# A change to a kernel

A Trainium2 kernel in Tile. Each change is traced through the code before it is run; then its result is given, and at the end why.

## The inputs

From the reference program:

~~~python
kernel_name = 'mk_gnn_resnorm_d1_gnn_r8_718a2d'
~~~

The reference program's inputs, by name, type and shape:

~~~text
x: float32 [6250, 64]
src: int32 [206250]
dst: int32 [206250]
edge_attr_64: float32 [206250, 64]
L0_gnn_Wq: float32 [3, 64, 64]
L0_gnn_bq: float32 [3, 64]
L0_gnn_Wk: float32 [3, 64, 64]
L0_gnn_bk: float32 [3, 64]
L0_gnn_Wv: float32 [3, 64, 64]
L0_gnn_bv: float32 [3, 64]
L0_gnn_We: float32 [3, 64, 64]
L0_gnn_Ws: float32 [3, 64, 64]
L0_gnn_bs: float32 [3, 64]
L0_gnn_ln_gamma: float32 [2, 64]
L0_gnn_ln_beta: float32 [2, 64]
~~~

## The kernel

This version passes the check below. Parts that the changes do not touch are left out, as marked.

~~~python
from contextlib import ExitStack
import concourse.bass as bass
import concourse.tile as tile
from concourse import mybir
from concourse.bass import ds
from concourse.masks import make_identity
from concourse._compat import with_exitstack
F32 = mybir.dt.float32
I32 = mybir.dt.int32
BF16 = mybir.dt.bfloat16
FP16 = mybir.dt.float16
F32R = mybir.dt.float32r
# ... lines 13 to 16 left out
P = 128
D = 64
L = 3
T = 4
CH = T * P
# ... lines 22 to 25 left out
W = 32
BITS = 5
FAR = 2.0**100
GS = 4
LB = 4
TC = 6
CE = TC * P
HT = TC // 2
# ... lines 34 to 68 left out
):
# ... lines 70 to 79 left out
    psum = ctx.enter_context(tc.tile_pool(name="psum", bufs=2, space=bass.MemoryType.PSUM))
    def ps(tag):
        return psum.tile([P, 512], F32, tag=tag, name=f"ps_{tag}")
# ... lines 83 to 100 left out
    pw = ps("a")
# ... lines 102 to 121 left out
    with tc.tile_pool(name="plan", bufs=1) as plan:
        NK = -(-NC // P)
        rows = plan.tile([P, NK, CH], I32, name="rows")
        first = plan.tile([P, NK], F32, name="first")
        last = plan.tile([P, NK], F32, name="last")
        nc.vector.memset(first, NONE)
        nc.vector.memset(last, -1.0)
        for k in range(NK):
            n = min(P, NC - k * P)
            nc.sync.dma_start(rows[:n, k, :], dst[k * P : k * P + n, :])
            nc.vector.tensor_reduce(first[:n, k : k + 1], rows[:n, k, :], AX.X, ALU.min)
            nc.vector.tensor_reduce(last[:n, k : k + 1], rows[:n, k, :], AX.X, ALU.max)
        nc.vector.tensor_scalar(first, first, -float(P), None, ALU.add)
# ... lines 135 to 142 left out
        p_lo, p_hi = ps("a"), ps("s")
        for k in range(NK):
            has = plan.tile([P, NB], F32, tag="has", bufs=2, name="has")
            nc.vector.tensor_scalar(has, base, first[:, k : k + 1], None, ALU.is_gt)
            nc.vector.scalar_tensor_tensor(has, base, last[:, k : k + 1], has, ALU.is_le, ALU.mult)
# ... lines 148 to 162 left out
        upto = plan.tile([NB, NB], F32, name="upto")
        nc.gpsimd.memset(upto, 1.0)
        nc.gpsimd.affine_select(
            out=upto, in_=upto, compare_op=ALU.is_ge, fill=0.0, base=0, pattern=[[1, NB]], channel_multiplier=-1
        )
        p_end, p_first = ps("p"), ps("g")
        nc.tensor.matmul(p_end[:, :NB], spread[:, 1, :], upto, start=True, stop=True)
# ... lines 170 to 218 left out
    for layer in range(L):
        table = dram.tile([NB * P, 2 * D], F32, name=f"table{layer}")
        with tc.tile_pool(name=f"node{layer}", bufs=2) as work:
            for g, n in groups:
                pt = ps("a")
# ... lines 224 to 227 left out
                pq = ps("s")
# ... lines 229 to 231 left out
                pe = ps("p")
# ... lines 233 to 235 left out
                for j in range(0, n, 2):
                    m = min(2, n - j)
                    pk = ps("g").rearrange("p (j c) -> p j c", j=2)
# ... lines 239 to 253 left out
        with tc.tile_pool(name=f"ahead{layer}", bufs=1) as ahead, tc.tile_pool(name=f"edge{layer}", bufs=2) as work:
            def load(pipe, iv):
                c = nc.values_load(
# ... lines 257 to 260 left out
                    skip_runtime_bounds_check_because="pairs of a block run from its first chunk to its last",
                )
                feat = pipe.intermediate_tile([P, T, 3 * D], F32, name="feat")
                to = pipe.intermediate_tile([P, CH], I32, name="to")
# ... lines 265 to 273 left out
                nc.sync.dma_start(to, dst[ds(c, 1), :].to_broadcast([P, CH]))
                nc.sync.dma_start(feat[:, :, 2 * D :], ea[ds(c, 1)].rearrange("o (t p) d -> p (o t) d", p=P))
                return feat, to, idx
            def attend(pipe, iv, loaded):
                feat, to, _ = loaded
                b = nc.values_load(
# ... lines 280 to 283 left out
                    skip_runtime_bounds_check_because="a count of blocks before the last",
# ... lines 285 to 288 left out
                nc.scalar.copy(q, qq[:, ds(b * P, P)])
                pt = ps("a")
# ... lines 291 to 293 left out
                nc.scalar.copy(featT, pt)
                p_s = ps("s")
                nc.tensor.matmul(p_s, q, featT, start=True, stop=True)
                score = work.tile([P, CH], F32, name="score")
                nc.vector.tensor_scalar(score, to, cur[:, 0:1], -BIG, ALU.not_equal, ALU.mult)
# ... lines 299 to 316 left out
                p_t = ps("p")
# ... lines 318 to 321 left out
                p_g = ps("g")
                for t in range(T):
                    vals = feat[:, t, :].rearrange("p (a d) -> p a d", d=D)[:, 0:3:2, :]
                    nc.tensor.matmul(
                        p_g[:, :P], probT[:, t * P : (t + 1) * P], vals, start=(t == 0), stop=(t == T - 1)
                    )
                nc.vector.scalar_tensor_tensor(
                    acc[:, ds(b * P, P)], acc[:, ds(b * P, P)], keep, p_g[:, :P], ALU.mult, ALU.add
# ... lines 330 to 333 left out
        with tc.tile_pool(name=f"post{layer}", bufs=2) as work:
# ... lines 335 to 337 left out
            for g, n in groups:
# ... lines 339 to 345 left out
                pt = ps("a")
# ... lines 347 to 349 left out
                nc.scalar.copy(wT[:, : n * P], pt[:, : n * P])
                po = ps("g")
# ... lines 352 to 364 left out
    with tc.tile_pool(name="end", bufs=1) as work:
# ... lines 366 to 403 left out
):
# ... lines 405 to 407 left out
    tiles = dst.shape[0] * T
    NT = (tiles - 1) // (LB * TC)
    REST = tiles - NT * LB * TC
    assert NT > LEAD[0] and REST <= TC
    NC = NT * LB + 1
    NK = -(-NC // P)
    R = P + 2
# ... lines 415 to 426 left out
    def size(k):
        return TC if k < NT else REST
# ... lines 429 to 432 left out
    feats = ctx.enter_context(tc.tile_pool(name="feats", bufs=FB))
    tos = ctx.enter_context(tc.tile_pool(name="tos", bufs=2))
    turns = ctx.enter_context(tc.tile_pool(name="turns", bufs=1))
    ahead = ctx.enter_context(tc.tile_pool(name="ahead", bufs=3))
    work = ctx.enter_context(tc.tile_pool(name="work", bufs=2))
# ... lines 438 to 441 left out
    sorts = early.enter_context(tc.tile_pool(name="sorts", bufs=2))
    psum = [early.enter_context(tc.tile_pool(name="psum0", bufs=1, space=bass.MemoryType.PSUM))]
    stock = [early.enter_context(tc.tile_pool(name="picks0", bufs=2))]
    bank_of = {"node": "g", "s0": "s", "s1": "s", "w0": "p", "w1": "p"}
    def ps(use):
        tag = bank_of.get(use, use)
        wide = 2 if len(psum) > 1 and tag == "x" else 1
        return psum[-1].tile(
            [P, wide * 512], F32, tag=tag, name=f"ps_{tag}", bufs={"a": 2, "x": 2}.get(tag, 1)
        )
# ... lines 452 to 456 left out
    def placed(layer, k):
        return k < NT and (layer > 0 or k >= U0)
    def picked(layer, k):
        if not placed(layer, k) or k < LEAD[layer]:
# ... lines 461 to 463 left out
    eaP = dram.tile([NT, P, LB * TC * D], F32, name="eaP")
# ... lines 465 to 468 left out
    HEAD = U0 * LB * TC
    src_a = const.tile([P, HEAD], I32, name="src_a")
    nc.sync.dma_start(src_a, src[:, :HEAD])
    src_b = const.tile([P, tiles], I32, name="src_b")
    loaded = {}
    filled = {}
    def fetch(layer, k):
        c0, m = batches[k]
        feat = feats.tile([P, LB * TC * 2 * D], F32, name="feat")
        if layer or placed(layer, k):
            half = feat[:, LB * TC * D :]
            if layer and placed(layer, k):
# ... lines 481 to 486 left out
        if not placed(layer, k):
# ... lines 488 to 501 left out
        feat = loaded[layer, k]
# ... lines 503 to 511 left out
    def indices(layer, k, c):
        i = (k * LB + c) * TC
# ... lines 514 to 521 left out
        pending.extend((layer, k, c) for c in range(batches[k][1]))
    def release(layer, upto, copy=nc.vector.tensor_copy):
        while pending and pending[0][0] == layer and pending[0][1] * LB + pending[0][2] < upto:
# ... lines 525 to 527 left out
            gate = gates.tile([P, TC], I32, name="gate")
            copy(gate[:, :n], index[:, i : i + n])
# ... lines 530 to 542 left out
    rows = [start[:, k * CE : (k + 1) * CE].bitcast(I32) for k in range(NK)]
    nc.vector.memset(rows[NK - 1], N)
    for k in range(NK):
# ... lines 546 to 548 left out
        nc.sync.dma_start(rows[k][:whole, :], dst[e0 : e0 + whole * CE].rearrange("(c e) -> c e", e=CE))
        if whole < n:
            e0 += whole * CE
            nc.sync.dma_start(
                rows[k][whole:n, : REST * P], dst[e0 : e0 + REST * P].rearrange("(c e) -> c e", e=REST * P)
# ... lines 554 to 580 left out
    places = dram.tile([NC, BITS + 1, CE], BF16, name="places")
# ... lines 582 to 586 left out
    tables = [dram.tile([(NB + 1) * P, R], F32, name=f"part{h}") for h in range(2)]
# ... lines 588 to 590 left out
    def locate(k, m):
        half = HE // 2
        for i in range(4):
# ... lines 594 to 596 left out
            bits = room[:, half : half + (BITS + 1) * half // 2].bitcast(BF16)
            bits = bits.rearrange("p (b e) -> p b e", b=BITS + 1)
            nc.vector.memset(bits[:m, BITS, :], 1.0)
            for b in reversed(range(BITS)):
                here = start[:, at] if b == BITS - 1 else place
# ... lines 602 to 608 left out
    bit = const.tile([P, BITS + 1], F32, name="bit")
    for b in (6, 5) + tuple(reversed(range(BITS))):
        h = bit[:, min(b, BITS) : min(b, BITS) + 1]
        nc.vector.tensor_scalar(h, own, 2.0**b, None, ALU.is_ge)
        nc.vector.scalar_tensor_tensor(own, h, -(2.0**b), own, ALU.mult, ALU.add)
    nc.vector.tensor_reduce(bit[:, BITS:], bit[:, :BITS], AX.X, ALU.add)
    nc.vector.tensor_scalar(bit[:, BITS:], bit[:, BITS:], -1.0, None, ALU.mult)
    nc.vector.tensor_scalar(bit[:, :BITS], bit[:, :BITS], 2.0, -1.0, ALU.mult, ALU.add)
    code = nodes.tile([P, GS * P], F32, name="qs", bufs=1)[:, : 2 * P]
    nc.vector.memset(code, 0.0)
    for j in range(LB):
        strip = slice(j * W, (j + 1) * W)
        for at in (j * (BITS + 1), P + j * W):
            nc.vector.tensor_copy(code[strip, at : at + BITS + 1], bit[strip, :])
    pc = ps("a")
    nc.tensor.transpose(pc[: LB * (BITS + 1), :P], code[:, : LB * (BITS + 1)], ident)
    nc.tensor.transpose(pc[:, P : 2 * P], code[:, P:], ident)
    codeT = const.tile([LB * (BITS + 1), P], BF16, name="codeT")
    nc.vector.tensor_scalar(codeT, pc[: LB * (BITS + 1), :P], FAR, None, ALU.mult)
# ... lines 628 to 633 left out
    for k in range(NK):
        n = min(P, NC - k * P)
        nc.vector.tensor_reduce(span[:n, k, 0:1], rows[k][:n, :], AX.X, ALU.min)
        nc.vector.tensor_reduce(span[:n, k, 1:2], rows[k][:n, :], AX.X, ALU.max)
# ... lines 638 to 644 left out
    def mask_out(k):
        n = min(P, NC - k * P)
        nc.vector.tensor_scalar(
            start[:n, k * CE : (k + 1) * CE], rows[k][:n], float(N), span[:n, k, 0:1], ALU.min, ALU.subtract
        )
    eq = const.tile([D, L, P], F32, name="eq")
    be = const.tile([P, L], F32, name="be")
    def widen(i):
        pw = ps("a")
# ... lines 654 to 674 left out
    def judge():
        for _ in range(3):
            yield
        first, last = ends[:, :, 0], ends[:, :, 1]
# ... lines 679 to 687 left out
        nc.vector.tensor_tensor(odd[:, 0, :], limit, first, ALU.is_gt)
# ... lines 689 to 694 left out
        nc.vector.tensor_tensor(odd[:, 1, :], first, limit, ALU.is_gt)
        nc.vector.tensor_tensor(odd[:, 0, :], odd[:, 0, :], odd[:, 1, :], ALU.max)
        yield
        nc.vector.scalar_tensor_tensor(odd[:, 1, :], last, -float(W), first, ALU.add, ALU.is_ge)
        nc.vector.tensor_tensor(odd[:, 0, :], odd[:, 0, :], odd[:, 1, :], ALU.max)
        yield
        nc.vector.scalar_tensor_tensor(
            odd[:, 1, : NC - 2], first[:, : NC - 2], float(W), first[:, 2:], ALU.add, ALU.is_gt
# ... lines 703 to 709 left out
    ROW_ONE, ROW_P, ROW_H, ROW_K = BITS, BITS + 1, BITS + 2, BITS + 3
# ... lines 711 to 719 left out
    odd = const.tile([P, GC * TC], BF16, name="odd")
    kbs = const.tile([P, NT, NP, LB], mybir.dt.uint8, name="kbs")
    four = const.tile([P, KB], F32, name="four")
    shift = const.tile([P, TC, 2], F32, name="shift")
    stamps = [const.tile([P, LB * TC, W], BF16, name=f"stamp{i}") for i in range(2)]
    def tools():
# ... lines 726 to 736 left out
        nc.vector.memset(odd.rearrange("p (c j s) -> p c j s", j=2, s=TC)[:, :, 1], 1.0)
# ... lines 738 to 744 left out
        at = [ident[:, i::W] for i in range(ROW_K + 1)]
# ... lines 746 to 757 left out
    def mark(g):
        c0 = g * GC
        m = min(GC, NT * LB - c0)
        n = m * TC
        H = 2 * m
        k, r0 = c0 // P, c0 % P
        S = src_b[:, c0 * TC : c0 * TC + n]
        misc = sorts.tile([P, ROWS, GC * TC], BF16, name="misc")[:, :, :n]
        pos = sorts.tile([P, GC * TC], F32, name="pos")[:, :n]
        room = sorts.tile([P, NW + 2, GC * TC], F32, name="spare", bufs=1)
# ... lines 768 to 772 left out
        flags = sorts.tile([P, 4, GC * TC], BF16, name="flags", bufs=1)
        adds = flags.rearrange("p r (i h) -> p r i h", i=HT)[:, :, :, :H]
        sofar = small.tile([1, NW, 2 * GC], F32, name="sofar", bufs=1)[:, :, :H]
        by = "p (h i) -> p h i"
# ... lines 777 to 790 left out
        total = ps("a")[0:1, : CELLS * H].rearrange("o (q h) -> o q h", q=CELLS)
# ... lines 792 to 809 left out
        for i in range(HT):
            before = ps("a")[:, : CELLS * H].rearrange("p (q h) -> p q h", q=CELLS)
# ... lines 812 to 834 left out
        pa = ps("a")
# ... lines 836 to 845 left out
        nc.scalar.copy(wide, el)
# ... lines 847 to 851 left out
        nc.scalar.copy(whole[0], S)
        nc.vector.copy_predicated(whole[0], wide.bitcast(I32), whole[1])
        nc.vector.tensor_scalar(whole[1], whole[0], P - 1, None, ALU.bitwise_and)
        nc.scalar.copy(misc[:, ROW_P - 1], whole[1])
# ... lines 856 to 859 left out
        nc.scalar.copy(misc[:, ROW_H - 1], other[0])
        nc.vector.tensor_scalar(other[1], whole[0], shift_by, KB - 1, ALU.logical_shift_right, ALU.bitwise_and)
        nc.scalar.copy(misc[:, ROW_K - 1], other[1])
        yield
        pn = ps("a")
        w0 = r0 // W * W
        wide = min(W, NC - k * P - w0)
        place = pn[:, : TC * wide].rearrange("p (t c) -> p c t", t=TC)[:, r0 - w0 : r0 - w0 + m]
        for t in range(TC):
# ... lines 869 to 874 left out
        nc.vector.tensor_copy(v.rearrange("p (c t) -> p c t", t=TC), place)
        for b in reversed(range(BITS)):
# ... lines 877 to 906 left out
    class Move:
# ... lines 908 to 913 left out
        def impress(self):
            misc, self.pos = marks[self.c0 // GC]
            self.at = (self.c0 % GC) * TC
            spots = slice(self.at, self.at + LB * TC)
            nc.scalar.copy(self.stamp[:, :, :BITS], misc[:, :BITS, spots].rearrange("p r c -> p c r"))
            nc.scalar.copy(
                self.stamp[:, :, ROW_P : ROW_K + 1], misc[:, BITS:, spots].rearrange("p r c -> p c r")
            )
        def row(self, h, i, t):
            for c in range(2 * i, 2 * i + 2):
                hit = sorts.tile([P, HE], BF16, name="hit", bufs=12)
                at = self.at + c * TC + h * HT + t
                nc.vector.tensor_scalar(hit, ruler, self.pos[:, at : at + 1], None, ALU.is_equal)
                self.hits[h, c, t] = hit
        def products(self, h, i, t):
            if not t:
                self.px = ps("x")
                if i:
                    self.pm = ps("m")
            for part in range(3):
                for j in range(2):
                    nc.tensor.matmul(
                        self.px[j * D : (j + 1) * D, :HE],
                        self.parts[2 * h + i].thirds[part][:, j, t * D : (t + 1) * D],
                        self.hits[h, 2 * i + j, t],
                        start=(t == 0 and part == 0),
                        stop=(t == HT - 1 and part == 2),
                    )
            if i:
                for c in range(LB):
                    nc.tensor.matmul(
                        self.pm[c * W : (c + 1) * W, :HE],
                        self.stamp[:, c * TC + h * HT + t, :],
# ... lines 947 to 952 left out
        def drain(self, h, i):
# ... lines 954 to 957 left out
            if i:
                if not h:
                    self.to = sorts.tile([P, CE], BF16, name="to", bufs=1)
                nc.scalar.copy(halves(self.to), spread(self.pm))
            if not h:
                self.eT[i] = sorts.tile([P, CE], F32, name="eT")
            nc.scalar.copy(halves(self.eT[i]), spread(self.px))
# ... lines 965 to 967 left out
        def across(self, i, h):
            pn = ps("a")
# ... lines 970 to 973 left out
            if placed(0, self.k):
                eN = filled[self.k][:, 2 * i * TC * D : 2 * (i + 1) * TC * D]
# ... lines 976 to 979 left out
            nc.scalar.copy(here, pn[:, :HE].rearrange("p (t j d) -> p t j d", j=2, d=D))
            kept = eaP[self.k, :, 2 * i * TC * D : 2 * (i + 1) * TC * D]
            if not placed(0, self.k):
# ... lines 983 to 988 left out
        def shade(self, h):
            if not h:
                self.mask = tos.tile([P, CE], BF16, name="mask", bufs=1)
            pm = ps("m")
            cols = slice(h * HE, (h + 1) * HE)
            nc.tensor.matmul(pm[:, :HE], codeW, self.to[:, cols], start=True, stop=True)
            nc.scalar.copy(self.mask[:, cols], pm[:, :HE])
            if h:
                nc.scalar.dma_start(maskS[self.k], self.mask)
        def index(self):
            k = self.k
            n = NP
            pi = ps("g")[:, : TC * 3 * LB].rearrange("p (t v c) -> p t v c", t=TC, v=3)
            pk = ps("a")[:LB, : n * P].rearrange("c (t h e) -> c t h e", t=n, h=2)
            those = self.to[:, : n * P].rearrange("p (t h e) -> p t h e", t=n, h=2)
            for h in range(2):
                nc.tensor.matmul(pk[:, :, h], keyc[:, h], those[:, :, h], start=True, stop=True)
            for t in range(TC):
                nc.tensor.matmul(
                    pi[:, t].rearrange("p v c -> p (v c)"),
                    self.to[:, t * P : (t + 1) * P],
# ... lines 1010 to 1013 left out
            mine = src_b[:, k * LB * TC : (k + 1) * LB * TC]
            nc.vector.tensor_tensor(
                mine.rearrange("p (c j t) -> p t c j", j=2, t=TC),
                pi[:, :, 0].rearrange("p t (c j) -> p t c j", j=2),
                shift.unsqueeze(2).to_broadcast([P, TC, LB // 2, 2]),
# ... lines 1019 to 1025 left out
            nc.scalar.copy(key.rearrange("c t e -> c (t e)"), pk.rearrange("c t h e -> c (t h e)"))
# ... lines 1027 to 1039 left out
    def sorter():
# ... lines 1041 to 1048 left out
        todo = [part for move in moves for part in move.parts]
        steps = [(part, t) for part in todo for t in range(HT)]
        for part in todo[:5]:
            part.load()
# ... lines 1053 to 1063 left out
        for n, move in enumerate(moves):
            if marked and (n + 2 >= len(moves) or moves[n + 2] is marked[0][1]):
                marking = mark(marked.pop(0)[0])
            for s in range(n * 4 * HT, (n + 1) * 4 * HT):
                part, t = steps[s]
                if part is move.parts[3] and not t and n + 1 < len(moves):
# ... lines 1070 to 1075 left out
                if n:
                    moves[n - 1].put(part.h, part.i, t)
                move.products(part.h, part.i, t)
# ... lines 1079 to 1085 left out
        for part in moves[-1].parts:
            for t in range(HT):
                moves[-1].put(part.h, part.i, t)
# ... lines 1089 to 1094 left out
    held = []
    lacking = []
    def split(w, y):
        at = w % HALF * WB
        here = parts[w // HALF][:, :, at : at + WB]
        nc.scalar.copy(here[:, 0], y)
# ... lines 1101 to 1123 left out
    class Picker:
        def __init__(self, layer):
# ... lines 1126 to 1129 left out
            self.free = list(range(self.room))
# ... lines 1131 to 1136 left out
        def aim(self):
            while self.free and self.todo and (self.layer, self.todo[0][0]) in self.ready:
# ... lines 1139 to 1150 left out
                at = self.free.pop(0)
                hot = stock[0].tile([P, NH, LB * P], F32R, name=f"hot{at}", bufs=1)[:, :, :n]
                first = t * LB * P
                for h in range(NH):
                    nc.vector.tensor_scalar(
                        hot[:, h], keys[self.layer, k][:, first : first + n], rank[:, h : h + 1], None, ALU.is_equal
                    )
                self.hots[k, t] = at, hot
        def swap(self, left=0):
            while len(self.swaps) > left:
# ... lines 1161 to 1163 left out
                nc.scalar.copy(spare, those[:, 0])
                nc.scalar.copy(those[:, 0], those[:, 1])
                nc.scalar.copy(those[:, 1], spare)
# ... lines 1167 to 1192 left out
        def batch(self, k):
            for pair, t0, m in self.picks(k):
# ... lines 1195 to 1198 left out
                px = ps(bank)[:, : m * 512].rearrange("p (t c b d) -> p t c b d", t=m, c=2, b=KB)
                for t in range(t0, t0 + m):
# ... lines 1201 to 1213 left out
                    if not any(t < more for more in self.plan[k][pair + 1 :]):
                        self.free.append(self.hots.pop((k, t))[0])
# ... lines 1216 to 1243 left out
    def project(layer, g, n, y):
        pt = ps("a")
# ... lines 1246 to 1250 left out
        pe = ps("a")
# ... lines 1252 to 1258 left out
        pk = ps("node")[:, : n * (D + 1)].rearrange("p (j c) -> p j c", j=n)
# ... lines 1260 to 1291 left out
    def finish(layer, g, n):
# ... lines 1293 to 1322 left out
        pt = ps("a")
# ... lines 1324 to 1326 left out
        nc.scalar.copy(wT[:, : n * P], pt[:, : n * P])
# ... lines 1328 to 1332 left out
        nc.vector.tensor_scalar(inv[:, :n], has, 1.0e-30, None, ALU.max)
        nc.vector.reciprocal(inv[:, :n], inv[:, :n])
        nc.vector.tensor_tensor(has, has, inv[:, :n], ALU.mult)
        vb = nodes.tile([P, GS, D], F32, name="vb", bufs=1)[:, :n]
        nc.vector.tensor_tensor(
            vb,
            bvb[:, layer : layer + 1, :].to_broadcast([P, n, D]),
            has.unsqueeze(2).to_broadcast([P, n, D]),
            ALU.mult,
        )
        nc.vector.tensor_tensor(vb, vb, sk[:, :, :D], ALU.add)
        yield
        po = ps("node")[:, : n * D].rearrange("p (j d) -> p j d", d=D)
        for j in range(n):
            nc.tensor.matmul(po[:, j, :], wT[:, j * P : (j + 1) * P], ve[:, layer, :], start=True, stop=True)
        y = nodes.tile([P, GS, D], F32, name="y")[:, :n]
        for j in range(n):
            nc.vector.scalar_tensor_tensor(
                y[:, j, :], po[:, j, :], inv[:, j : j + 1], vb[:, j, :], ALU.mult, ALU.add
            )
        nc.vector.tensor_scalar(y, y, 0.0, None, ALU.max)
        if layer < L - 1:
            yield from norm(y, n, layer, not at_end and g + 2 * GS > NB)
            if not at_end:
                yield
            nc.sync.dma_start(
                xts[layer + 1][g * P : (g + n) * P, :].rearrange("(j p) d -> p j d", p=P), y
            )
            written.add((layer, g))
            yield
            yield from project(layer + 1, g, n, y)
            return
        top = small.tile([P, GS], F32, name="high")[:, :n]
        nc.vector.tensor_reduce(top, y, AX.X, ALU.max)
        nc.vector.tensor_tensor(y, y, top.unsqueeze(2).to_broadcast([P, n, D]), ALU.subtract)
        ex = stock[0].tile([P, GS, D], F32, name="ex", bufs=1)[:, :n]
        nc.scalar.activation(ex, y, AF.Exp)
        if at_end:
            nc.scalar.preload_act_table(AF.Ln)
        nc.vector.tensor_tensor(y, y, xr, ALU.add)
        yield
        lse = small.tile([P, GS], F32, name="lse")
        nc.vector.tensor_reduce(lse[:, :n], ex, AX.X, ALU.add)
        nc.scalar.activation(lse[:, :n], lse[:, :n], AF.Ln)
        if at_end:
            nc.scalar.preload_act_table(AF.Sqrt)
        yield
        for j in range(n):
            nc.vector.tensor_scalar(y[:, j, :], y[:, j, :], lse[:, j : j + 1], None, ALU.subtract)
        yield from norm(y, n, None, not at_end and g + 2 * GS > NB)
        full = min(n, N // P - g)
        if full:
            nc.sync.dma_start(out[g * P : (g + full) * P, :].rearrange("(j p) d -> p j d", p=P), y[:, :full])
        if full < n:
            nc.sync.dma_start(out[(g + full) * P :, :], y[: N - (g + full) * P, full, :])
    active = []
    ending = []
    written = set()
    def advance(those=None):
        those = active if those is None else those
        for g in list(those):
            if next(g, those) is those:
                those.remove(g)
    class Unit:
        def __init__(self, layer, c, m):
            self.layer, self.c, self.m = layer, c, m
            self.rows = m * W
            self.k = c // LB
            self.tiles = size(self.k)
            self.cols = self.tiles * P
            self.halves = [slice(0, HE), slice(HE, self.cols)]
            self.q = ahead.tile([P, LB * W], F32, name="q")
            self.placed = placed(layer, self.k)
            self.plain = not layer and not self.placed
        def shade(self):
            if self.placed:
                self.mask = tos.tile([P, CE], BF16, name="shade")
                nc.sync.dma_start(self.mask, maskS[self.k])
        def cover(self):
            n = self.m * (BITS + 1)
# ... lines 1413 to 1418 stand in the diff
                nc.tensor.matmul(pc[: self.rows, :w], codeT[:n, : self.rows], to[:n, cols], start=True, stop=True)
                nc.scalar.copy(self.mask[: self.rows, cols], pc[: self.rows, :w])
        def ask(self):
            self.b = []
            for j in range(self.m):
                b = nc.values_load(
                    base[0:1, self.c + j : self.c + j + 1],
                    engines=(ENG.SP,),
                    min_val=0,
                    max_val=NB * P,
                    skip_runtime_bounds_check_because="the least of a chunk's nodes, NB*128 at most",
                )
                self.b.append(b)
                nc.sync.dma_start(self.q[:, j * W : (j + 1) * W], qq[self.layer][:, ds(b, W)])
        def feat(self, j):
            return loaded[self.layer, self.k][:, j]
        def across(self):
            self.featT = []
            if not self.placed:
                self.cover()
            for _ in range(self.m if self.layer else 1):
                self.more()
        def more(self):
            j = len(self.featT)
            if j == self.m:
                return
            if self.layer and j == LB - 1:
                self.featT.append(stock[0].tile([P, CE], F32, name="fourth", bufs=2))
            else:
                self.featT.append(work.tile([P, CE], F32, name="featT", bufs=6))
            if not self.plain:
                self.turned(j, True)
        def turned(self, j, back):
            kept = eaS[self.c + j, :, : self.cols]
            here = self.featT[j][D:, : self.cols]
            if back:
                nc.sync.dma_start(here, kept)
            else:
                nc.sync.dma_start(kept, here)
        def turn(self, j):
            self.more()
            if self.plain:
                for cols in self.halves:
                    pt = ps("a")
                    w = cols.stop - cols.start
                    for t in range(w // P):
                        rows = self.feat(j)[:, cols.start // P + t].rearrange("p h d -> p (h d)")
                        nc.tensor.transpose(pt[:, t * P : (t + 1) * P], rows, ident)
                    nc.scalar.copy(self.featT[j][:, cols], pt[:, :w])
                return
            pt = ps("a")
            n = self.tiles // 2
            assert 2 * n == self.tiles
            rows = self.feat(j)[:, :, 0].rearrange("p t d -> p (t d)")
            for t in range(n):
                nc.tensor.transpose(pt[:, t * P : (t + 1) * P], rows[:, 2 * t * D : 2 * (t + 1) * D], ident)
            featT = self.featT[j][:D, : self.cols].rearrange("d (i h e) -> d i h e", h=2, e=P)
            for h in range(2):
                nc.scalar.copy(
                    featT[:, :, h, :], pt[h * D : (h + 1) * D, : n * P].rearrange("d (i e) -> d i e", e=P)
                )
        def scores(self, h):
            n, cols = self.rows, self.halves[h]
            w = cols.stop - cols.start
            p_s = ps(f"s{h}")
            for j in range(self.m):
                rows = slice(j * W, (j + 1) * W)
                nc.tensor.matmul(p_s[rows, :w], self.q[:, rows], self.featT[j][:, cols], start=True, stop=True)
            self.scored = p_s
        def most(self, h):
            n, cols = self.rows, self.halves[h]
            w = cols.stop - cols.start
            p_s = self.scored
            if h and self.plain and self.k >= NT:
                self.turned(0, False)
            if not h:
                self.part = work.tile([P, R], F32, name="part", bufs=3)
                self.prob = work.tile([P, CE], F32, name="prob", bufs=1)
                self.top = small.tile([P, 2], F32, name="most")
            nc.vector.tensor_tensor_reduce(
                out=self.prob[:n, cols],
                in0=p_s[:n, :w],
                in1=self.mask[:n, cols],
                scale=1.0,
                scalar=self.top[:n, 0:1] if h else M_INIT,
                op0=ALU.add,
                op1=ALU.max,
                accum_out=self.top[:n, h : h + 1],
            )
            if not h:
                return
            neg = self.part[:n, P : P + 1]
            nc.vector.tensor_scalar(neg, self.top[:n, 1:2], -1.0, -M_INIT, ALU.mult, ALU.min)
            nc.scalar.activation(
                self.prob[:n, : self.cols],
                self.prob[:n, : self.cols],
                AF.Exp,
                bias=neg,
                accum_out=self.part[:n, P + 1 : P + 2],
            )
        def weights(self, h):
            n, cols = self.rows, self.halves[h]
            t0, m = h * HT, (cols.stop - cols.start) // P
            p_t = ps(f"w{h}")[:, : m * P].rearrange("p (t n) -> p t n", t=m)
            for t in range(m):
                at = (t0 + t) * P
                nc.tensor.transpose(p_t[:, t, :n], self.prob[:n, at : at + P], ident[:n, :n])
# ... lines 1526 to 1535 stand in the diff
                        p_g[rows, :].rearrange("n (h d) -> n h d", h=2),
                        self.probT[:, t, rows],
                        batch[:, j, t],
# ... lines 1539 to 1545 stand in the diff
                    continue
                nc.sync.dma_start(
                    tables[(self.c + j) % 2][ds(self.b[j], W), :], self.part[j * W : (j + 1) * W, :]
                )
    widen(0)
    first = begin(*groups[0])
    next(first)
    mask_out(0)
    rest = locate(0, U0 * LB)
    next(rest)
    release(0, LB + 1)
    next(first, None)
    next(rest)
    release(0, LB + 2)
    for _ in first:
        pass
    for _ in rest:
        pass
    release(0, LB + 3)
    nc.vector.tensor_copy(base, ends[:, :, 0])
    release(0, 2 * LB)
    active.append(begin(*groups[1]))
    active.append(divide())
    active.append(late())
    active.append(judge())
    advance()
    sorting = sorter()
    waiting = [begin(g, n) for g, n in groups[2:]]
    chunks = {}
    NU = len(units)
    def ask(layer, u):
        if u < NU:
            chunks[layer, u] = Unit(layer, *units[u])
            chunks[layer, u].ask()
    rooms = [(0, k) for k in range(2, FB)]
    def serve():
        while rooms:
            layer, k = rooms[0]
            if k < NU:
                if not (layer, k) in loaded:
                    fetch(layer, k)
                if not layer and placed(0, k) and k not in moved:
                    return
                await_turn(layer, k)
            elif layer + 1 < L and k - NU < FB:
                if not layer and k - NU not in crossed:
                    return
                fetch(layer + 1, k - NU)
            rooms.pop(0)
    def room(layer, k):
        rooms.append((layer, k))
        serve()
    def move(n):
        for _ in range(n):
            next(sorting, None)
            serve()
    keys = {}
    def decode(layer, k):
        n = picked(layer, k) if k < NT else 0
        if n and (layer, k) not in keys and (layer or k in moved):
            room = max(PICKS[layer]) * P
            keys[layer, k] = stock[0].tile([P, room], FP16, name="keys")
            nc.sync.dma_start(
                keys[layer, k][:, : n * P],
                keyS[k].rearrange("t c e -> (t c e)")[: n * P].partition_broadcast(P),
            )
    class Line:
# ... lines 1613 to 1625 stand in the diff
        def weights(self, u, h):
            if u >= 0:
                chunks[self.layer, u].weights(h)
        def products(self, u, h):
            if u >= 0:
                chunks[self.layer, u].scores(h)
        def most(self, u, h):
            if u >= 0:
                chunks[self.layer, u].most(h)
        def scores(self, u, h):
            self.products(u, h)
            self.most(u, h)
        def begun(self):
            for u in range(self.stored, self.summed):
                chunks[self.layer, u].store(0)
                self.halved = u
        def store(self):
            for u in range(self.stored, self.summed):
                chunks[self.layer, u].store(1 if self.halved == u else None)
                self.stored = u + 1
            ended = sum(units[self.stored - 1]) if self.stored else 0
            while self.todo and self.todo[0][0] <= ended:
                ending.append(finish(self.layer, *self.todo.pop(0)[1]))
    def step(n=1):
        for _ in range(n):
            advance()
    current = [0]
    def close_up(n=1):
        step(n)
        for _ in range(n):
            advance(ending)
        if lacking or held:
            reload(current[0] + 1)
    ask(0, 0)
    chunks[0, 0].across()
    chunks[0, 0].shade()
    serve()
    for layer in range(L):
        line = Line(layer)
        assert not picked(layer, 0)
        def free(u, j):
            lead = 2 * LB if not layer else min(2 * LB, LB + u)
            release(layer, u * LB + j + (0 if not layer else 1) + lead, nc.scalar.copy)
        picker = Picker(layer)
        for u in range(NU - 2):
            this = chunks[layer, u]
            picking = picker.batch(u + 1)
            n = len(picker.picks(u + 1))
# ... lines 1674 to 1680 stand in the diff
            for j in range(LB):
# ... lines 1682 to 1693 stand in the diff
                    if not layer and placed(0, u + 1):
                        line.most(u - 1, 1)
                a, b = -(-n * j // LB), -(-n * (j + 1) // LB)
# ... lines 1697 to 1704 stand in the diff
                    step()
                if not layer:
                    move(pace - pace // 2)
                    if j == 0:
                        line.most(u - 1, 0)
                    for _ in range(b - a):
                        next(picking, None)
                    move(pace // 2)
                    picker.evacuate()
                if j == 0:
                    if not layer:
                        line.products(u - 1, 1)
                        if not placed(0, u + 1):
                            line.most(u - 1, 1)
                    ask(layer, u + 1)
                    if not placed(layer, u + 1):
# ... lines 1721 to 1726 stand in the diff
                        chunks[layer, u + 1].shade()
                if j == 3:
                    line.store()
            assert next(picking, None) is None
            if any(not pair for _, pair, *_ in picker.swaps):
                picker.flush()
            picker.ready.update(keys)
            picker.aim()
            for k in range(u + 2, u + 4):
                decode(layer, k)
        picker.flush()
        more = layer + 1 < L
        for _ in sorting:
            pass
        serve()
        assert not picker.todo and not picker.hots
        if more:
            current[0] = layer
            lacking.extend(range(NW))
            if not layer:
                early.close()
                psum.append(ctx.enter_context(tc.tile_pool(name="psum", bufs=1, space=bass.MemoryType.PSUM)))
                bank_of.update({"g": "p", "node": "a", "s1": "p", "w0": "s"})
                stock[0] = ctx.enter_context(tc.tile_pool(name="picks", bufs=2))
                parts.append(stock[0].tile([P, 2, HALF * WB, D], F32R, name="parts", bufs=1))
        u = NU - 2
        full = chunks[layer, u]
        line.sums(u - 2)
        line.refill(u - 2)
        line.scores(u - 1, 0)
        full.turn(0)
        free(u, 0)
        line.scores(u - 1, 1)
        ask(layer, u + 1)
        last = chunks[layer, u + 1]
        last.across()
        last.shade()
        close_up()
        full.turn(1)
        free(u, 1)
        line.store()
        line.weights(u - 1, 0)
        close_up()
        full.turn(2)
        free(u, 2)
        line.weights(u - 1, 1)
        full.turn(3)
        free(u, 3)
        free(u, 4)
        assert not pending
        close_up()
        line.scores(u, 0)
        line.scores(u, 1)
        line.sums(u - 1)
        line.refill(u - 1)
# ... lines 1782 to 1787 stand in the diff
        line.scores(u + 1, 0)
        line.scores(u + 1, 1)
        line.sums(u)
        line.refill(u)
        line.store()
        close_up()
        line.weights(u + 1, 0)
        line.weights(u + 1, 1)
        close_up()
        line.sums(u + 1)
        line.refill(u + 1)
        line.store()
        close_up()
        if more:
            decode(layer + 1, 0)
            decode(layer + 1, 1)
            decode(layer + 1, 2)
            ask(layer + 1, 0)
            chunks[layer + 1, 0].across()
            chunks[layer + 1, 0].shade()
        while active or len(ending) > 1:
            close_up()
        while ending and (not more or (layer, groups[-1][0]) not in written):
            close_up()
        if more:
            assert all((layer, g) in written for g, n in groups)
            for k in range(FB):
                if (layer + 1, k) not in loaded:
                    fetch(layer + 1, k)
                if k:
                    await_turn(layer + 1, k)
                else:
                    gather_all(layer + 1, k)
            while lacking or held:
                reload(layer + 1)
            while ending:
                close_up()
def kernel_body(tc: tile.TileContext, *args):
    nc = tc.nc
    with tc.tile_pool(name="flag", bufs=1) as pool:
        irregular = pool.tile([1, 1], I32, name="irregular")
        with tc.manual_schedule(engines={ENG.PE, ENG.DVE, ENG.Activation, ENG.SP, ENG.Pool}):
            main_path(tc, *args, irregular)
        flag = nc.values_load(irregular[0:1, 0:1], min_val=0, max_val=1, skip_runtime_bounds_check_because="a comparison")
        with tc.If(flag > 0):
            general_path(tc, *args)
_W = ["Wq", "bq", "Wk", "bk", "Wv", "bv", "We", "Ws", "bs", "ln_gamma", "ln_beta"]
def kernel(**inputs):
    import numpy as np
    import concourse.bacc as bacc
    from concourse.bass_utils import run_bass_kernel_spmd
    x, src, dst, ea = (np.asarray(inputs[n]) for n in ("x", "src", "dst", "edge_attr_64"))
    N, E = x.shape[0], src.shape[0]
    NP, NC = -(-N // P) * P, -(-E // CH)
    EP = NC * CH
    arrays = {
        "x": np.concatenate([x, np.zeros((NP - N, D), x.dtype)]),
        "src": np.ascontiguousarray(
            np.concatenate([src, np.zeros(EP - E, src.dtype)]).reshape(NC, T, P).transpose(2, 0, 1).reshape(P, NC * T)
        ),
        "dst": np.concatenate([dst, np.full(EP - E, NP, dst.dtype)]).reshape(NC, CH),
        "ea": np.concatenate([ea, np.zeros((EP - E, D), ea.dtype)]).reshape(NC, CH, D),
    }
    for n in _W:
        arrays[n] = np.ascontiguousarray(inputs[f"L0_gnn_{n}"])
    arrays = {f"in_{n}": a for n, a in arrays.items()}
    nc = bacc.Bacc("TRN2", target_bir_lowering=False, num_devices=1)
    args = [nc.dram_tensor(n, a.shape, mybir.dt.from_np(a.dtype), kind="ExternalInput").ap() for n, a in arrays.items()]
    args.append(nc.dram_tensor("out_0", (N, D), F32, kind="ExternalOutput").ap())
    with tile.TileContext(nc) as tc:
        kernel_body(tc, *args)
    r = run_bass_kernel_spmd(nc, [arrays], core_ids=[0])
    return r.results[0]["out_0"]
~~~

## The check

Each version is built for the chip and then run in the instruction-level simulator with its race detector on. The run must end, and the outputs must be finite and agree with the reference within bounds. A version can fail by a data race, a semaphore race, a deadlock, NaN or inf, wrong values, a read of memory that it has not written, or a refusal by the build. The simulator fills memory that was never written with NaN and refuses most reads of bytes that still belong to an earlier tile. Tile gives a tile its slot at its first write; tiles of one tag take their slots in the order in which the code first writes them, while other ready work may be reordered; a deadlock over slots is found when the kernel is built.

## Change 1, to the kernel above

~~~diff
--- before.py
+++ after.py
@@ -1413,6 +1413,9 @@
             self.mask = tos.tile([P, CE], BF16, name="shade")
             to = self.mask
             nc.sync.dma_start(to[:n, :], places[self.c : self.c + self.m].rearrange("c b e -> (c b) e"))
+        def uncode(self):
+            n = self.m * (BITS + 1)
+            to = self.mask
             for cols in self.halves:
                 w = cols.stop - cols.start
                 pc = ps("a")
@@ -1526,10 +1529,12 @@
             if not h:
                 self.probT = work.tile([P, TC, P], F32, name="probT", bufs=1)
             nc.scalar.copy(self.probT[:, t0 : t0 + m, :n], p_t[:, :, :n])
-        def sums(self):
-            p_g = ps("g")[:, :P]
+        def sums(self, first, upto):
+            if not first:
+                self.summed = ps("g")[:, :P]
+            p_g = self.summed
             batch = loaded[self.layer, self.k]
-            for t in range(self.tiles):
+            for t in range(first, upto):
                 for j in range(self.m):
                     rows = slice(j * W, (j + 1) * W)
                     nc.tensor.matmul(
@@ -1539,7 +1544,8 @@
                         start=(t == 0),
                         stop=(t == self.tiles - 1),
                     )
-            nc.scalar.copy(self.part[: self.rows, :P], p_g[: self.rows, :])
+            if upto == self.tiles:
+                nc.scalar.copy(self.part[: self.rows, :P], p_g[: self.rows, :])
         def store(self, half=None):
             for j in range(self.m):
                 if half is not None and j // 2 != half:
@@ -1613,13 +1619,19 @@
         def __init__(self, layer):
             self.layer = layer
             self.todo = list(zip(done, groups))
-            self.stored = self.summed = 0
+            self.stored = self.summed = self.tile = 0
             self.halved = -1
-        def sums(self, u):
-            if u < 0:
+        def sums(self, u, upto=TC):
+            if u < self.summed:
                 return
-            chunks[self.layer, u].sums()
-            self.summed = u + 1
+            this = chunks[self.layer, u]
+            upto = min(upto, this.tiles)
+            if upto > self.tile:
+                this.sums(self.tile, upto)
+                self.tile = upto
+            if upto == this.tiles:
+                self.summed = u + 1
+                self.tile = 0
         def refill(self, u):
             if u >= 0:
                 room(self.layer, u + FB)
@@ -1674,7 +1686,7 @@
             pace = 0 if layer else 6 if u < 3 else 3
             while not opened:
                 move(1)
-            line.sums(u - 2)
+            line.sums(u - 2, 2)
             line.products(u - 1, 0)
             if waiting:
                 active.append(waiting.pop(0))
@@ -1682,12 +1694,18 @@
                 picker.quarter = j
                 if j == 2:
                     line.weights(u - 1, 0)
+                if j == 0:
+                    line.sums(u - 2, 4)
                 this.turn(j)
                 if j == 0:
+                    line.sums(u - 2, 5 if layer else TC)
+                if j == 0 and not layer:
                     line.refill(u - 2)
-                free(u, j)
+                if j or not layer:
+                    free(u, j)
                 if j == 0 and layer:
                     line.most(u - 1, 0)
+                if j == 1 and layer:
                     line.products(u - 1, 1)
                 if j == 1:
                     line.begun()
@@ -1697,8 +1715,12 @@
                 if layer:
                     for i in range(max(b - a, 1)):
                         next(picking, None)
-                        if not i and not j:
+                        if not i and j == 1:
                             line.most(u - 1, 1)
+                    if not j:
+                        line.sums(u - 2)
+                        line.refill(u - 2)
+                        free(u, j)
                 if j == 0:
                     close_up()
                 else:
@@ -1721,6 +1743,8 @@
                         chunks[layer, u + 1].across()
                 if j == 2:
                     line.weights(u - 1, 1)
+                    if not this.placed:
+                        this.uncode()
                     decode(layer, u + 2)
                     if placed(layer, u + 1):
                         chunks[layer, u + 1].across()
@@ -1782,6 +1806,7 @@
         line.store()
         close_up()
         last.turn(0)
+        last.uncode()
         line.weights(u, 0)
         line.weights(u, 1)
         close_up()
~~~

### Trace

1. Hunks in the diff's order.
   - `cover` is cut. It keeps the allocation of tag "shade" in `tos` (2 slots) and the DMA from `places`. The `codeT` matmuls through `ps("a")` and the copy into the mask move to `uncode`.
   - `Unit.sums(first, upto)` takes a range of tiles and holds its "g" tile in `Unit.summed`. The copy into `part` runs only at the last tile.
   - `Line` gains `tile`, and `Line.sums(u, upto=TC)` resumes.
   - In the main loop the sums come in pieces (2, 4, then 5 or TC, then the rest). In layers 1 and 2, `refill` and `free(u, 0)` come after the picking of quarter 0, while `products(u-1,1)` and `most(u-1,1)` go to quarter 1.
   - `this.uncode()` is called at j == 2, and `last.uncode()` in the tail.

2. The counter. With u = 0 and 1 the calls pass -2 and -1, both below `summed` = 0, so `if u < self.summed:` returns.
   - At u = 2, layer 0: `sums(0, 2)` runs tiles 0-1 and sets tile = 2. The next call runs 2-3. The third, with TC = 6, runs 4-5, copies, and sets `summed` = 1, tile = 0.
   - At u = 2, layer 1: the pieces are 0-1, 2-3, 4, then `line.sums(u - 2)` runs 5.
   - Tail: the loop ends at u = NU-3 with `summed` = NU-4, so `line.sums(u - 2)` with u = NU-2 asks for NU-4 and runs it whole. The final unit has REST tiles, and `upto = min(upto, this.tiles)` ends it at REST.
   `Unit.summed` is a PSUM view and `Line.summed` a number. They sit on different objects, so there is no clash. Every tile is multiplied exactly once.

3. Accumulation left open. The matmuls keep `start=(t == 0)`, and each j writes its own 32 rows, one quadrant. All four starts fall in the first piece. By the Trainium skill's PSUM page a start clears bits only in its own bank and quadrants, so matmuls put between pieces harm the sum only if they hit the same bank. Which uses share it?
   - Layer 0: "g" is shared with "node" and `index`. From `sums(u-2, 2)` to the piece ending at TC the code issues `products(u-1, 0)` (tag "s"), a `waiting` append that runs nothing, and `turn(0)` (tag "a"). `move` and `close_up` come afterwards, so no "g" tile is asked for in between.
   - Layers 1 and 2: `"g": "p"` and `"s1": "p"`, with w1 also on "p" and one slot. Between the pieces come s0 (tag "s"), `turn(0)` ("a"), `most(u-1, 0)`, and the picking of quarter 0. The s1 products would need "p" while the sum is open, a deadlock over the slot, but `if j == 1 and layer:` puts them after the copy into `part`.

4. Does the picking use "p"? The lines that set `bank` are left out. Before the change the s1 tile stood in "p" across the first `next(picking, None)` and was read by `most` after it, so that first pick could not have taken the single "p" slot. `px = ps(bank)[:, : m * 512]` can need two banks when m = 2, and only tag "x" is made wide. Later picks of quarter 0 are not shown to keep off "p"; nothing printed points to it. The printed tags fill eight banks: a 2, x 4, s 1, p 1.

5. The scores of u-1 in layers 1 and 2. `self.scored` is one attribute. It goes s0 by `products(u-1, 0)`, is read by `most(u-1, 0)` at j = 0, becomes s1 at j = 1, and is read by `most(u-1, 1)` after the first pick of j = 1, since `if not i and j == 1:` meets a loop of at least one trip. `weights(u-1, 0)` at j = 2 transposes `prob` after that Exp. w0 goes to "s", last read at j = 0. w1 goes to "p", last read at j = 1. The next `sums(u-1, 2)` takes "p" after the w1 copy into `probT`. Each reader precedes the next owner.

6. Could later `products` hold `featT` too long? Tag "featT" has 6 slots and "fourth" 2: two units in layers 1 and 2. Unit u+1 gets its four tiles in `across()` at j == 2 of iteration u and takes over the slots of u-1. The last readers of those are `products(u-1, 1)`, now at j == 1. `turn(1)` before it calls `more`, which returns at `if j == self.m:`. The margin shrank but the order holds.

7. `probT`, `prob` and `part`. `probT` has one slot. Unit u-1 writes it at j = 2, and unit u-2's sums end at j = 0. `prob` has one slot. It is rewritten by `most(u-1, 0)` at j = 0, after the transposes of the previous iteration. `part` has 3: unit u-1 takes one by j = 1, u-2 awaits `begun` and `store` at j = 1 and 3, and u-3 was stored in the previous iteration. `begun` at j == 1 runs after `summed` has advanced, so it stores the finished copy.

8. Refill and free. `refill(u - 2)` may put a new feat tile in the slot of u-2. In layers 1 and 2 it comes after the completing `line.sums(u - 2)`, and in layer 0 after the TC piece. `free(u, 0)` still follows the refill. Does quarter 0's picking for u+1 need what this refill fetches, unit u-2+FB? FB's value is left out. `lead` of 2*LB releases chunks up to unit u+2 in iteration u, which calls for FB of at least 4. Unit u+1 would then be fetched an iteration earlier or more. This closes on the printed leads, though not on FB itself.

9. Masks: who writes them before `most` reads? `uncode` is needed for each unplaced unit: layer 0 with k < U0, and the last unit in every layer.
   - Unit 0: `across()` runs the DMA before the loop, `uncode` at u = 0, j = 2, and `most(0, 0)` at u = 1, j = 0.
   - A middle unplaced unit v: DMA at iteration v-1, j = 0, `uncode` at iteration v, `most` at v+1.
   - The last: `last.across()`, then `last.turn(0)` and `last.uncode()`, both before `line.scores(u + 1, 0)`.
   - Unit NU-2 has no `uncode` in the tail. With k = NT-1 it is placed in layers 1 and 2, and in layer 0 if U0 < NT. U0 is left out, but placing units from U0 to NT-1 in layer 0 makes sense only so.

10. `uncode` itself. It reads `to[:n, cols]`, n = 24 rows for m = 4, and copies PSUM over the same columns of the same tile after the matmul has read them. The second half's codes lie in other columns and remain. Two "shade" slots: the DMA for v+1 at iteration v, j = 0, takes the slot of v-1, whose `most(u - 1, 1)` stands just before `ask` in that branch. In the tail `last.across()` follows `line.scores(u - 1, 1)`. The matmul operands are bf16 and the output PSUM, as before, and the mask copy runs on the scalar engine, which may read PSUM.

11. Weighing. The riskiest new access is the sum left open in the single "p" bank across quarter 0 of layers 1 and 2. It closes by `if j == 1 and layer:` before `line.products(u - 1, 1)`, with the completing `line.sums(u - 2)` ahead of it. Second is the late `uncode`, closed by its calls preceding every `most` of an unplaced unit. What remains open rests on unprinted lines (`bank`, FB, U0), and the printed lines lean to the safe side. The forecast is a pass.

Verdict before the run: it passes the check (chance of passing: 86 in 100).

### Result

The version passed the check.

## Why change 1 passed

A near version deadlocked:

~~~text
DeadlockException: Deadlock detected!
Tile feat_35769 (needed by I-35770, InstDMACopy from kernel.py::481) is waiting for a slot of tag 'feat' (without tag= or offset=, a tile's tag is its name) of pool 'feats' (bufs=4); all of that tag's slots are held by feat_34707, feat_34888, feat_34972, feat_35019.
Tile ps_p_35727 (needed by I-35728, InstMatmult from kernel.py::1489) is waiting for a slot of tag 'p' of pool 'psum' (bufs=1); all of that tag's slots are held by ps_p_35695.
If the tiles on a line above must be live at the same time, raise bufs= for their tag or give some of them another tag.
  line 1882, in kernel: with tile.TileContext(nc) as tc:
~~~

From that version to this one:

~~~diff
--- before.py
+++ after.py
@@ -1696,8 +1696,8 @@
                     line.weights(u - 1, 0)
                 if j == 0:
-                    line.sums(u - 2, 3 if layer else 4)
+                    line.sums(u - 2, 4)
                 this.turn(j)
                 if j == 0:
-                    line.sums(u - 2, 4 if layer else TC)
+                    line.sums(u - 2, 5 if layer else TC)
                 if j == 0 and not layer:
                     line.refill(u - 2)
@@ -1706,4 +1706,5 @@
                 if j == 0 and layer:
                     line.most(u - 1, 0)
+                if j == 1 and layer:
                     line.products(u - 1, 1)
                 if j == 1:
@@ -1715,6 +1716,5 @@
                     for i in range(max(b - a, 1)):
                         next(picking, None)
-                        if not i and not j:
-                            line.sums(u - 2, 5)
+                        if not i and j == 1:
                             line.most(u - 1, 1)
                     if not j:
~~~

The riskiest place is the sum of unit u-2 held open across quarter 0 in layers 1 and 2. There `bank_of.update({"g": "p", ...  "s1": "p", ...})` puts that sum and the second half of the scores on tag "p", which has one slot. `if j == 1 and layer:` issues `line.products(u - 1, 1)` only in quarter 1. By then the `line.sums(u - 2)` under `if not j:` has run the last tile and copied the sum into `part`, so the slot can be freed.

In the near version `line.products(u - 1, 1)` stood in quarter 0, before the pieces that finish the sum. Its message has `ps_p_35727`, wanted by a matmul (I-35728), waiting for tag 'p' of pool 'psum' (bufs=1), held by `ps_p_35695`. Line 1489, counted back from the hunk at 1529, is the matmul in `Unit.scores`, and of its two halves only "s1" goes to 'p', so the waiting tile is the second-half scores. In the code's order the tile that took 'p' just before it and was not yet read out is the open sum. The rest of the sum came later in the code, and `tc.manual_schedule` with `ENG.PE` among its engines keeps the matmuls in the code's order, so the slot could not come free. The feat line fits the same stall: all four slots are held, and `line.refill(u - 2)` follows the sum.

The rule is that a tile needs a free slot of its tag. It comes from Tile's slot handling and from the message.

On a chip. No chip run of this version is shown, and a pass in the simulator leaves that open.

The trace in hindsight. The forecast was right. Step 3 decided it: it named the very deadlock that the near version met, "The s1 products would need "p" while the sum is open", and the line that prevents it.



Step 4 rested on the left-out lines that set `bank`; the clean build settles that the picks of quarter 0 do not block on "p". Step 8 left FB open; bufs=4 of pool 'feats' in the near version's message, with `bufs=FB`, gives 4, the least that the step called for. Step 9 guessed at U0, whose value stays unprinted; the pass shows only that no mask was read unready in this run.

To carry over. When a PSUM accumulation is split into pieces around other work, map every tag used between the first and last piece through `bank_of`, and check that none asks for the same single slot before the copy that ends the sum.
